# A change to a kernel

A Trainium2 kernel in Tile for eight cores. Each change is traced through the code before it is run; then its result is given, and at the end why.

## The inputs

From the reference program:

~~~python
kernel_name = 'mk_prb_d1_jaxref_r8_2254c7'
~~~

The reference program's inputs, by name, type and shape, before any split over the cores:

~~~text
L0_attn_x: bfloat16 [2, 1024, 512]
L0_attn_wq_a: bfloat16 [192, 512]
L0_attn_q_norm_w: bfloat16 [192]
L0_attn_wq_b: bfloat16 [6144, 192]
L0_attn_wkv_a: bfloat16 [128, 512]
L0_attn_kv_norm_w: bfloat16 [64]
L0_attn_wkv_b: bfloat16 [8192, 64]
L0_attn_wo: bfloat16 [512, 4096]
L0_ffn_w12: bfloat16 [1024, 512]
L0_ffn_b12: bfloat16 [1024]
L0_ffn_w3: bfloat16 [512, 512]
L0_ffn_b3: bfloat16 [512]
~~~

## The kernel

This version passes the check below.

~~~python
from collections import deque
import numpy as np
import ml_dtypes
import concourse.bass as bass
from concourse import mybir
BF = mybir.dt.bfloat16
F16 = mybir.dt.float16
F32 = mybir.dt.float32
AF = mybir.ActivationFunctionType
ALU = mybir.AluOpType
ET = mybir.EngineType
G8 = [list(range(8))]
C8 = ("core_a", "core_b", "hbm")
def input_shard_spec():
    return {
        "L0_attn_x": ("core_a", None, None),
        "L0_attn_wq_b": (C8, None),
        "L0_attn_wkv_b": (C8, None),
        "L0_attn_wo": (None, C8),
        "L0_ffn_w12": (C8, None),
        "L0_ffn_w3": (C8, None),
    }
def _tables():
    bf = ml_dtypes.bfloat16
    ident = np.eye(128, dtype=np.float32)
    perm = np.zeros((128, 128), np.float32)
    for hh in range(2):
        for i in range(32):
            for two in range(2):
                perm[hh * 64 + 2 * i + two, hh * 64 + two * 32 + i] = 1
    const = np.concatenate([ident, perm], axis=1).astype(bf)
    freqs = (1.0 / 10000.0 ** (np.arange(0, 64, 2, dtype=np.float32) / np.float32(64))).astype(np.float32)
    tabk = np.zeros((4, 128, 128), np.float32)
    tabq = np.zeros((4, 128, 512), np.float32)
    mask = np.zeros((4, 128, 128), np.float32)
    p = np.arange(128)
    for j in range(4):
        tok = 4 * np.arange(256) + j
        ang = (tok[None, :].astype(np.float32) * freqs[p % 32][:, None]).astype(np.float32)
        sign = np.where((p % 64) < 32, 1.0, -1.0)[:, None]
        tabq[j, :, 0:256] = np.cos(ang)
        tabq[j, :, 256:512] = np.sin(ang) * sign
        for i in range(2):
            t = (512 * i + 4 * p + j)[:, None].astype(np.float32)
            a = (t * freqs[None, :]).astype(np.float32)
            tabk[j, :, 32 * i:32 * i + 32] = np.cos(a)
            tabk[j, :, 64 + 32 * i:96 + 32 * i] = np.sin(a)
        key = 4 * (p % 32) + p // 32
        ok = (key[:, None] <= (4 * np.arange(32) + j)[None, :]).astype(np.float32)
        mask[j] = np.tile(ok, (1, 4))
    return const, tabk, tabq.astype(np.float16), mask.astype(bf)
def kernel(tc, ins, outs):
    nc = tc.nc
    out = outs[0]
    x = ins["L0_attn_x"]
    const_np, tabk_np, tabq_np, mask_np = _tables()
    const_d = nc.inline_tensor(const_np, name="const_tab")
    tabk_d = nc.inline_tensor(tabk_np, name="ropek_tab")
    tabq_d = nc.inline_tensor(tabq_np, name="ropeq_tab")
    mask_d = nc.inline_tensor(mask_np, name="mask_tab")
    with (
        tc.sbuf_pool(name="sb", bufs=1) as sb,
        tc.sbuf_pool(name="wk", bufs=2) as wk,
        tc.sbuf_pool(name="pt", bufs=6) as pt,
        tc.psum_pool(name="ps", bufs=1) as ps,
    ):
        def S_tile(shape, dt, name):
            return ps.tile(shape, dt, tag="S", bufs=3, name=name)
        def M_tile(shape, dt, name):
            return ps.tile(shape, dt, tag="M", bufs=2, name=name)
        W1all = sb.tile([96, 2, 8, 512], BF, name="W1all")
        kall = sb.tile([128, 8, 256], BF, name="kall")
        fall = sb.tile([128, 8, 768], BF, name="fall")
        oall = sb.tile([128, 2, 8, 512], BF, name="oall")
        og = sb.tile([128, 2, 8, 512], BF, name="og")
        def row(ap):
            return ap.rearrange("j p f -> p (j f)")
        cst = sb.tile([128, 256], BF, name="cst")
        wqn = sb.tile([128, 4, 192], BF, name="wqn")
        wkvb = sb.tile([128, 8, 64], BF, name="wkvb")
        wqp = sb.tile([128, 2, 192], BF, name="wqp")
        wkva = sb.tile([128, 512], BF, name="wkva")
        wqa = sb.tile([96, 2, 512], BF, name="wqa")
        w12 = sb.tile([128, 512], BF, name="w12")
        w3 = sb.tile([64, 512], BF, name="w3")
        xq = sb.tile([128, 2, 512], BF, name="xq")
        tabk = sb.tile([128, 128], F32, name="tabk")
        tabq = sb.tile([128, 512], F16, name="tabq")
        mask = sb.tile([128, 128], BF, name="mask")
        wo = sb.tile([128, 4, 512], BF, name="wo")
        kvw = sb.tile([128, 64], BF, name="kvw")
        b3 = sb.tile([128, 512], BF, name="b3")
        qnw_b = sb.tile([96, 2], BF, name="qnw_b")
        b12_b = sb.tile([128, 8], BF, name="b12_b")
        wqb = ins["L0_attn_wq_b"].rearrange("(h d) k -> d h k", h=4)
        man = tc.manual_schedule(engines={ET.PE, ET.Activation, ET.DVE, ET.Pool, ET.SP})
        col = tc.collective(replica_groups=G8, shared_outs=[W1all[:], kall[:], fall[:], oall[:], og[:]], sems=8, stream="w")
        ident, perm_p = cst[:, 0:128], cst[:, 128:256]
        mhalf = sb.tile([128, 4], F32, name="mhalf")
        Cv = sb.tile([128, 8, 65], BF, name="Cv")
        def rstd_of(dst, var, eps, mul, n):
            t = wk.tile([128, n], F32, tag="rs_t", name="rs_t")
            nc.vector.tensor_scalar(out=t[:], in0=var, scalar1=mul, scalar2=eps, op0=ALU.mult, op1=ALU.add)
            nc.gpsimd.tensor_tensor(out=dst, in0=t[:], in1=mhalf[:, 0:n], op=ALU.pow)
        with man, col as cc:
            j_sp = nc.sync.partition_id() % 4
            b_dve = nc.vector.partition_id() // 4
            nc.gpsimd.memset(mhalf[:], -0.5)
            nc.gpsimd.memset(Cv[:, :, 64:65], 1.0)
            xs = x[0].rearrange("(i p j) h -> p i j h", p=128, j=4)
            nc.scalar.dma_start(out=cst[:], in_=const_d[:, :])
            nc.scalar.dma_start(out=wkva[:], in_=ins["L0_attn_wkv_a"][:, :])
            nc.scalar.dma_start(out=wqn[:], in_=wqb[0:128])
            nc.sync.dma_start(out=xq[:], in_=xs[:, :, bass.ds(j_sp, 1), :].rearrange("p i j h -> p i (j h)"))
            nc.scalar.dma_start(out=wkvb[:], in_=ins["L0_attn_wkv_b"].rearrange("(h d) c -> d h c", d=128))
            for hh in range(2):
                nc.scalar.dma_start(out=wqp[64 * hh:64 * hh + 64], in_=wqb[128:192, hh::2, :])
            nc.sync.dma_start(out=tabk[:], in_=row(tabk_d[bass.ds(j_sp, 1), :, :]))
            nc.sync.dma_start(out=kvw[:], in_=ins["L0_attn_kv_norm_w"].rearrange("(o c) -> o c", o=1).to_broadcast([128, 64]))
            nc.sync.dma_start(out=wqa[:], in_=ins["L0_attn_wq_a"].rearrange("(k p) h -> p k h", p=96))
            nc.sync.dma_start(out=qnw_b[:], in_=ins["L0_attn_q_norm_w"].rearrange("(k p) -> p k", p=96))
            nc.sync.dma_start(out=tabq[:], in_=row(tabq_d[bass.ds(j_sp, 1), :, :]))
            nc.sync.dma_start(out=w12[:], in_=ins["L0_ffn_w12"][:, :])
            nc.sync.dma_start(out=w3[:], in_=ins["L0_ffn_w3"][:, :])
            nc.sync.dma_start(out=mask[:], in_=row(mask_d[bass.ds(j_sp, 1), :, :]))
            nc.sync.dma_start(out=wo[:], in_=ins["L0_attn_wo"].rearrange("(n p) d -> p n d", p=128))
            nc.sync.dma_start(out=b12_b[:], in_=ins["L0_ffn_b12"].rearrange("(r p) -> p r", p=128))
            nc.sync.dma_start(out=b3[:], in_=ins["L0_ffn_b3"].rearrange("(o c) -> o c", o=1).to_broadcast([128, 512]))
            s_w1, s_k, s_f, s_o, s_g = cc.sems[0:2], cc.sems[2], cc.sems[3], cc.sems[4:6], cc.sems[6:8]
            def send(dst, src, sem):
                inc = cc.remote_dma_broadcast_einops(dst, src, remote_sem=sem, repeat="R p f -> S p R f")
                cc.wait_inc(sem, inc, acquire=[dst])
            def bank(tag, shape, dt, name):
                return ps.tile(shape, dt, tag=tag, bufs=1, name=name)
            warm = sb.tile([128, 4], F32, name="warm")
            nc.scalar.activation(out=warm[:], in_=mhalf[:], func=AF.Exp)
            st = sb.tile([128, 2, 6], F32, name="st")
            mv = sb.tile([128, 2, 2], F32, name="mv")
            for i in range(2):
                nc.vector.bn_stats(out=st[:, i, :], in_=xq[:, i, :])
                nc.vector.bn_aggr(out=mv[:, i, :], in_=st[:, i, :])
            rs = sb.tile([128, 2], F32, name="rs")
            rstd_of(rs[:], mv[:, :, 1], 1e-5, 1.0, 2)
            xn = sb.tile([128, 2, 512], BF, name="xn")
            for i in range(2):
                nc.vector.tensor_scalar(out=xn[:, i, :], in0=xq[:, i, :], scalar1=mv[:, i, 0:1], scalar2=rs[:, i:i + 1],
                                        op0=ALU.subtract, op1=ALU.mult)
            wkvaT = sb.tile([128, 4, 128], BF, name="wkvaT")
            pst = S_tile([128, 4, 128], BF, "wkvaT_ps")
            for kc in range(4):
                nc.tensor.transpose(pst[:, kc, :], wkva[:, 128 * kc:128 * kc + 128], ident)
            nc.scalar.copy(out=wkvaT[:], in_=pst[:])
            W1 = sb.tile([96, 2, 2, 2, 128], BF, name="W1")
            qcps = S_tile([96, 2, 2, 2, 64], F32, "qc_ps")
            for p in range(2):
                for kh in range(2):
                    for hh in range(2):
                        h = 2 * p + hh
                        nc.tensor.matmul(qcps[:, p, kh, 1 - hh, :], wqn[:, h, 96 * kh:96 * kh + 96], wkvb[:, 2 * h, :],
                                         start=True, stop=True)
            peps = S_tile([96, 2, 2, 128], BF, "pe_ps")
            for p in range(2):
                for kh in range(2):
                    nc.tensor.transpose(peps[:, p, kh, :], wqp[:, p, 96 * kh:96 * kh + 96], perm_p)
            def w1_evict(p):
                nc.scalar.copy(out=W1[:, p, 0], in_=qcps[:, p].rearrange("a k h c -> a k (h c)"))
                nc.scalar.copy(out=W1[:, p, 1], in_=peps[:, p])
            def w1_send(p):
                send(W1all[:, p], W1[:, p].rearrange("a t k c -> a (t k c)"), s_w1[p])
            w1_evict(0)
            w1_send(0)
            xT = sb.tile([128, 4, 256], BF, name="xT")
            for i in range(2):
                pst = M_tile([128, 4, 128], BF, "xT_ps")
                for kc in range(4):
                    nc.tensor.transpose(pst[:, kc, :], xn[:, i, 128 * kc:128 * kc + 128], ident)
                if i == 0:
                    nc.scalar.copy(out=xT[:, :, 0:128], in_=pst[:])
                else:
                    nc.vector.tensor_copy(out=xT[:, :, 128:256], in_=pst[:])
            wqaT = sb.tile([128, 4, 192], BF, name="wqaT")
            pst = bank("acc", [128, 4, 192], BF, "wqaT_ps")
            for kc in range(4):
                for kh in range(2):
                    nc.tensor.transpose(pst[:, kc, 96 * kh:96 * kh + 96], wqa[:, kh, 128 * kc:128 * kc + 128], ident[0:96, 0:96])
            nc.scalar.copy(out=wqaT[:], in_=pst[:])
            kvps = bank("pv0", [128, 2, 128], F32, "kv_ps")
            for i in range(2):
                for kc in range(4):
                    nc.tensor.matmul(kvps[:, i, :], xT[:, kc, 128 * i:128 * i + 128], wkvaT[:, kc, :], start=kc == 0, stop=kc == 3)
            ssq = sb.tile([128, 2], F32, name="kssq")
            junk = sb.tile([128, 192], F32, name="junk")
            for i in range(2):
                nc.scalar.activation(out=junk[:, 0:64], in_=kvps[:, i, 0:64], func=AF.Square, accum_out=ssq[:, i:i + 1])
            kcat = sb.tile([128, 2, 128], BF, name="kcat")
            kpay = sb.tile([128, 256], BF, name="kpay")
            pe = kvps[:, :, 64:128].rearrange("p i (f two) -> p two i f", two=2)
            ck = tabk[:, 0:64].rearrange("p (i f) -> p i f", i=2)
            sk = tabk[:, 64:128].rearrange("p (i f) -> p i f", i=2)
            rt = sb.tile([128, 4, 2, 32], F32, name="rt")
            nc.vector.tensor_tensor(out=rt[:, 0], in0=pe[:, 0], in1=ck, op=ALU.mult)
            nc.vector.tensor_tensor(out=rt[:, 1], in0=pe[:, 1], in1=sk, op=ALU.mult)
            krs = sb.tile([128, 2], F32, name="krs")
            rstd_of(krs[:], ssq[:], 1e-6, 1.0 / 64, 2)
            nc.vector.tensor_tensor(out=rt[:, 2], in0=pe[:, 0], in1=sk, op=ALU.mult)
            nc.vector.tensor_tensor(out=rt[:, 3], in0=pe[:, 1], in1=ck, op=ALU.mult)
            nc.vector.tensor_tensor(out=kcat[:, :, 0:32], in0=rt[:, 0], in1=rt[:, 1], op=ALU.subtract)
            nc.vector.tensor_tensor(out=kcat[:, :, 32:64], in0=rt[:, 2], in1=rt[:, 3], op=ALU.add)
            kTps = S_tile([128, 256], BF, "kT_ps")
            for i in range(2):
                nc.vector.scalar_tensor_tensor(out=kcat[:, i, 64:128], in0=kvps[:, i, 0:64], scalar=krs[:, i:i + 1], in1=kvw[:],
                                               op0=ALU.mult, op1=ALU.mult)
            qaps = bank("pv1", [128, 2, 192], F32, "qa_ps")
            for i in range(2):
                for kc in range(4):
                    nc.tensor.matmul(qaps[:, i, :], xT[:, kc, 128 * i:128 * i + 128], wqaT[:, kc, :], start=kc == 0, stop=kc == 3)
            for i in range(2):
                nc.tensor.transpose(kTps[:, 128 * i:128 * i + 128], kcat[:, i, :], ident)
            nc.vector.tensor_copy(out=kpay[:], in_=kTps[:])
            send(kall[:], kpay[:], s_k)
            qssq = sb.tile([128, 2], F32, name="qssq")
            for i in range(2):
                nc.scalar.activation(out=junk[:], in_=qaps[:, i, :], func=AF.Square, accum_out=qssq[:, i:i + 1])
            w1_evict(1)
            qrs = sb.tile([128, 2], F32, name="qrs")
            rstd_of(qrs[:], qssq[:], 1e-6, 1.0 / 192, 2)
            w1_send(1)
            qan = sb.tile([128, 2, 192], BF, name="qan")
            for i in range(2):
                nc.vector.tensor_scalar(out=qan[:, i, :], in0=qaps[:, i, :], scalar1=qrs[:, i:i + 1], scalar2=None, op0=ALU.mult)
            qnw = sb.tile([96, 2], F32, name="qnw")
            nc.vector.tensor_copy(out=qnw[:], in_=qnw_b[:])
            qaT = sb.tile([96, 2, 256], BF, name="qaT")
            qTps = S_tile([96, 2, 256], BF, "qT_ps")
            fpay = sb.tile([128, 768], BF, name="fpay")
            pst = bank("acc", [128, 768], BF, "f_ps")
            for kc in range(4):
                nc.tensor.transpose(pst[:, 128 * kc:128 * kc + 128], w12[:, 128 * kc:128 * kc + 128], ident)
            for mc in range(4):
                nc.tensor.transpose(pst[:, 512 + 64 * mc:576 + 64 * mc], w3[:, 128 * mc:128 * mc + 128], ident[0:64, 0:64])
            nc.scalar.copy(out=fpay[:], in_=pst[:])
            for kh in range(2):
                for i in range(2):
                    nc.tensor.transpose(qTps[:, kh, 128 * i:128 * i + 128], qan[:, i, 96 * kh:96 * kh + 96], ident)
                nc.vector.tensor_scalar(out=qaT[:, kh, :], in0=qTps[:, kh, :], scalar1=qnw[:, kh:kh + 1], scalar2=None, op0=ALU.mult)
            QAs = [sb.tile([128, 8, 4, 32], BF, name=f"QA{s}") for s in range(4)]
            QBs = [sb.tile([128, 8, 4, 32], BF, name=f"QB{s}") for s in range(4)]
            cosq = tabq[:, 0:256].unsqueeze(1).to_broadcast([128, 2, 256])
            sinq = tabq[:, 256:512].unsqueeze(1).to_broadcast([128, 2, 256])
            def qproj(sp, half):
                p, u = sp // 2, sp % 2
                QA, QB = QAs[sp], QBs[sp]
                pss = []
                for ty in (1, 0):
                    pq = M_tile([128, 2, 256], F32, f"q{ty}_ps")
                    for rr in range(2):
                        r = 4 * u + 2 * half + rr
                        for kh in range(2):
                            nc.tensor.matmul(pq[:, rr, :], W1all[:, p, r, ty * 256 + kh * 128:ty * 256 + kh * 128 + 128],
                                             qaT[:, kh, :], start=kh == 0, stop=kh == 1)
                    pss.append(pq)
                pqpe, pqc = pss
                def qv(t, lo):
                    return t[lo:lo + 64, :, 2 * half:2 * half + 2, :].rearrange("p g h m -> p h g m")
                def sv(t, lo):
                    return t[lo:lo + 64].rearrange("p h (g m) -> p h g m", m=32)
                raw = wk.tile([128, 2, 256], BF, tag="raw", name="raw")
                t1 = wk.tile([128, 2, 256], BF, tag="t1", name="t1")
                t2 = wk.tile([128, 2, 256], BF, tag="t2", name="t2")
                nc.vector.tensor_copy(out=raw[:], in_=pqpe[:])
                for a in range(4):
                    b = a ^ 1
                    eng = nc.vector if a < 2 else nc.gpsimd
                    eng.tensor_tensor(out=t2[32 * a:32 * a + 32], in0=raw[32 * b:32 * b + 32], in1=sinq[32 * b:32 * b + 32], op=ALU.mult)
                nc.scalar.copy(out=qv(QB, 0), in_=sv(pqc, 0))
                nc.scalar.copy(out=qv(QA, 64), in_=sv(pqc, 64))
                nc.vector.tensor_tensor(out=t1[:], in0=raw[:], in1=cosq, op=ALU.mult)
                nc.vector.tensor_tensor(out=qv(QA, 0), in0=sv(t1, 0), in1=sv(t2, 0), op=ALU.add)
                nc.vector.tensor_tensor(out=qv(QB, 64), in0=sv(t1, 64), in1=sv(t2, 64), op=ALU.add)
            def send_f():
                send(fall[:], fpay[:], s_f)
            def send_o(p):
                send(oall[:, p], opay[:, p, :], s_o[p])
            send_f()
            qproj(0, 0)
            qproj(0, 1)
            KA = sb.tile([128, 8, 4, 32], BF, name="KA")
            KB = sb.tile([128, 8, 4, 32], BF, name="KB")
            def ksel(lo):
                return kall[lo:lo + 64, bass.ds(b_dve * 4, 4), :].rearrange("p j (k m) -> p j k m", m=32)
            def kdst(K, lo):
                return K[lo:lo + 64].rearrange("p k j m -> p j k m")
            nc.vector.tensor_copy(out=KA[:].rearrange("p k j m -> p j k m"),
                                  in_=kall[:, bass.ds(b_dve * 4, 4), :].rearrange("p j (k m) -> p j k m", m=32))
            nc.vector.tensor_copy(out=kdst(KB, 0), in_=ksel(64))
            nc.vector.tensor_copy(out=kdst(KB, 64), in_=ksel(0))
            KAf = KA[:].rearrange("p k j m -> p k (j m)")
            KBf = KB[:].rearrange("p k j m -> p k (j m)")
            cps = bank("acc", [128, 8, 64], BF, "c_ps")
            for k in range(8):
                nc.tensor.transpose(cps[:, k, :], KBf[0:64, k, :], ident[0:64, 0:64])
            nc.vector.tensor_copy(out=Cv[:, :, 0:64], in_=cps[:])
            woT = sb.tile([128, 4, 512], BF, name="woT")
            opay = sb.tile([128, 2, 512], BF, name="opay")
            def wo_trans(hp):
                pst = M_tile([128, 2, 512], BF, "wo_ps")
                for hh in range(2):
                    h = 2 * hp + hh
                    for nb in range(4):
                        nc.tensor.transpose(pst[:, hh, 128 * nb:128 * nb + 128], wo[:, nb, 128 * h:128 * h + 128], ident)
                nc.vector.tensor_copy(out=woT[:, 2 * hp:2 * hp + 2, :], in_=pst[:])
            def wo_absorb(p):
                pso = M_tile([128, 512], F32, "ov_ps")
                for hh in range(2):
                    h = 2 * p + hh
                    nc.tensor.matmul(pso[64 * hh:64 * hh + 64, :], wkvb[:, 2 * h + 1, :], woT[:, h, :], start=True, stop=True)
                nc.vector.tensor_copy(out=opay[:, p, :], in_=pso[:])
                send_o(p)
            b12 = sb.tile([128, 8], F32, name="b12")
            b12h = sb.tile([128, 8], F32, name="b12h")
            xb = sb.tile([128, 2, 512], F32, name="xb")
            x4 = sb.tile([128, 4, 256], BF, name="x4")
            osb = sb.tile([128, 2, 512], BF, name="osb")
            rall = sb.tile([128, 2, 8, 4], F32, name="rall")
            scale = 1.0 / float(np.sqrt(np.float32(192.0)))
            def small_prep():
                nc.gpsimd.tensor_copy(out=b12[:], in_=b12_b[:])
                nc.gpsimd.tensor_scalar(out=b12h[:], in0=b12_b[:], scalar1=0.5, scalar2=None, op0=ALU.mult)
                for i in range(2):
                    nc.gpsimd.tensor_tensor(out=xb[:, i, :], in0=xq[:, i, :], in1=b3[:], op=ALU.add)
            def ffn1(m):
                pf = M_tile([128, 2, 256], F32, "f12_ps")
                for t in range(2):
                    for kc in range(4):
                        nc.tensor.matmul(pf[:, t, :], fall[:, 4 * t + m, 128 * kc:128 * kc + 128], xT[:, kc, :],
                                         start=kc == 0, stop=kc == 3)
                th = wk.tile([128, 256], F32, tag="th", name="th")
                a = wk.tile([128, 256], F32, tag="fa", name="fa")
                v = wk.tile([128, 256], F32, tag="fv", name="fv")
                nc.scalar.activation(out=th[:], in_=pf[:, 0, :], func=AF.Tanh, scale=0.5, bias=b12h[:, m:m + 1])
                nc.vector.tensor_scalar(out=a[:], in0=pf[:, 0, :], scalar1=b12[:, m:m + 1], scalar2=0.5, op0=ALU.add, op1=ALU.mult)
                nc.vector.scalar_tensor_tensor(out=v[:], in0=pf[:, 1, :], scalar=b12[:, 4 + m:5 + m], in1=a[:], op0=ALU.add, op1=ALU.mult)
                nc.vector.scalar_tensor_tensor(out=x4[:, m, :], in0=th[:], scalar=1.0, in1=v[:], op0=ALU.add, op1=ALU.mult)
            accs = {}
            def ffn2(tb):
                accs[tb] = ps.tile([128, 512], F32, tag="acc", bufs=1, name=f"acc{tb}")
                for mc in range(4):
                    nc.tensor.matmul(accs[tb][:], x4[:, mc, 128 * tb:128 * tb + 128], fall[:, :, 512 + 64 * mc:576 + 64 * mc],
                                     start=mc == 0, stop=False, skip_group_check=True)
            OTs = {}
            def otrans(tb, sp, On):
                tp = M_tile([128, 4, 128], BF, "oT_ps")
                for g in range(4):
                    nc.tensor.transpose(tp[:, g, :], On[:, g, :], ident)
                OT = wk.tile([128, 4, 4, 32], BF, tag="OT", bufs=5, name="OT")
                nc.vector.tensor_copy(out=OT[:], in_=tp[:].rearrange("p g (h m) -> p h g m", h=4))
                OTs[tb, sp] = OT
            def oproj(tb, sp):
                p, u = sp // 2, sp % 2
                OT = OTs[tb, sp]
                for h in range(4):
                    nc.tensor.matmul(accs[tb][:], OT[:, h].rearrange("p g m -> p (g m)"), oall[:, p, 4 * u + h, :],
                                     start=False, stop=(sp == 3 and h == 3), skip_group_check=True)
            ov = out.rearrange("b (i p j) h -> i p b (j h)", p=128, j=4)
            def ship(tb):
                nc.vector.tensor_tensor(out=osb[:, tb, :], in0=accs[tb][:], in1=xb[:, tb, :], op=ALU.add)
                send(og[:, tb], osb[:, tb, :], s_g[tb])
                nc.sync.dma_start(out=ov[tb], in_=og[:, tb].rearrange("p (b j) f -> p b (j f)", b=2))
            def chunk_list(tb):
                o = 4 * tb
                ch = [[(s, o + g, o + g) for g in range(4)] for s in (0, 1)]
                for k in range(o):
                    ch += [[(s, k, o + g) for g in range(4)] for s in (0, 1)]
                for s in (0, 1):
                    ch.append([(s, o, o + 1), (s, o, o + 2), (s, o, o + 3), (s, o + 2, o + 3)])
                ch.append([(s, o + 1, o + g) for s in (0, 1) for g in (2, 3)])
                return ch
            steps, pvseq = [], []
            for tb in (1, 0):
                for sp in range(4):
                    ch = chunk_list(tb)
                    first = len(steps)
                    steps += [(tb, sp, c, ch[c]) for c in range(len(ch))]
                    pvseq += [first + c for c in range(2, len(ch))] + [first, first + 1]
            last_of = {}
            for k in pvseq:
                last_of[steps[k][0], steps[k][1]] = k
            Ptiles, pvt, fillers = {}, {}, deque()
            def emit_S(n):
                tb, sp, c, ch = steps[n]
                Q = (QAs[sp], QBs[sp])
                sps = S_tile([128, 512], F32, "s_ps")
                i = 0
                while i < 4:
                    e = i
                    while e < 3 and ch[e + 1][:2] == ch[i][:2] and ch[e + 1][2] == ch[e][2] + 1:
                        e += 1
                    s, k, g0 = ch[i]
                    w = e - i + 1
                    nc.tensor.matmul(sps[:, 128 * i:128 * (i + w)], (KAf, KBf)[s][:, k, :],
                                     Q[s][:, g0:g0 + w].rearrange("p g h m -> p (g h m)"), start=True, stop=True)
                    i = e + 1
                P = pt.tile([128, 4, 128], BF, tag="Pd" if c < 2 else "P", bufs=4 if c < 2 else 6, name="P")
                nc.scalar.activation(out=P[:].rearrange("p u f -> p (u f)"), in_=sps[:], func=AF.Exp, scale=scale)
                if c < 2:
                    nc.gpsimd.tensor_tensor(out=P[:], in0=P[:], in1=mask[:].unsqueeze(1).to_broadcast([128, 4, 128]), op=ALU.mult)
                Ptiles[n] = P
            def emit_PV(n):
                tb, sp, c, ch = steps[n]
                if (tb, sp) not in pvt:
                    pvt[tb, sp] = [ps.tile([128, 512], F32, tag=f"pv{s}", bufs=1, name=f"pv{s}") for s in range(2)]
                    pvt[tb, sp].append([0, 0])
                total = sum(1 for t in steps if t[0] == tb and t[1] == sp for (s, k, g) in t[3] if s == 0)
                P = Ptiles.pop(n)
                for i, (s, k, g) in enumerate(ch):
                    cnt = pvt[tb, sp][2]
                    gg = g % 4
                    nc.tensor.matmul(pvt[tb, sp][s][:, gg * 65:gg * 65 + 65], P[:, i, :], Cv[:, k, :],
                                     start=cnt[s] == 0, stop=cnt[s] == total - 1, skip_group_check=True)
                    cnt[s] += 1
                if n == last_of[tb, sp]:
                    On = wk.tile([128, 4, 128], BF, tag="On", name="On")
                    for s in range(2):
                        pvv = pvt[tb, sp][s][:, 0:260].rearrange("p (g c) -> p g c", c=65)
                        rv = rall[:, tb, 2 * sp + s, :]
                        nc.vector.reciprocal(out=rv, in_=pvv[:, :, 64])
                        nc.vector.tensor_tensor(out=On[:, :, 64 * s:64 * s + 64], in0=pvv[:, :, 0:64],
                                                in1=rv.unsqueeze(2).to_broadcast([128, 4, 64]), op=ALU.mult)
                    after_set(tb, sp, On)
            now = [0]
            def push(cost, fn, *args, at=0):
                fillers.append((at, cost, lambda: fn(*args)))
            def after_set(tb, sp, On):
                push(300, otrans, tb, sp, On, at=now[0] + 2)
                if tb == 1 and sp == 1:
                    push(1050, ffn2, 1)
                    push(1050, oproj, 1, 0)
                if tb == 1 and sp >= 1 or tb == 0:
                    push(1050, oproj, tb, sp, at=now[0] + 4)
                if sp == 3:
                    push(100, ship, tb, at=now[0] + 4)
                    if tb == 1:
                        push(1050, ffn2, 0)
            for sp in (1, 2, 3):
                push(1060, qproj, sp, 0)
                push(1060, qproj, sp, 1)
                if sp == 1:
                    push(530, wo_trans, 0)
                    push(530, wo_absorb, 0)
                    push(530, wo_trans, 1)
                    push(530, wo_absorb, 1)
                    push(0, small_prep)
            for m in range(4):
                push(1050, ffn1, m, at=14)
            credit = 0
            n_steps = len(steps)
            for i in range(n_steps + 4):
                now[0] = i
                if i < n_steps:
                    emit_S(i)
                if i >= 4:
                    emit_PV(pvseq[i - 4])
                credit = min(credit + 420, 900)
                while fillers and fillers[0][0] <= i and credit > 0:
                    _, cost, fn = fillers.popleft()
                    credit -= cost
                    fn()
            while fillers:
                fillers.popleft()[2]()
~~~

## The check

Each version is built for the chip and then run in the instruction-level simulator with its race detector on. The run must end, and the outputs must be finite and agree with the reference within bounds. A version can fail by a data race, a semaphore race, a deadlock, NaN or inf, wrong values, a read of memory that it has not written, or a refusal by the build. The simulator fills memory that was never written with NaN and refuses most reads of bytes that still belong to an earlier tile. Tile gives a tile its slot at its first write; tiles of one tag take their slots in the order in which the code first writes them, while other ready work may be reordered; a deadlock over slots is found when the kernel is built. The race detector takes semaphore waits and drains, with what follows from them, as order. Queue order serves between TensorE's matmuls and transposes, except in the row-tile case below; on another engine it does not order a compute instruction's write after an earlier compute instruction's read, whatever the distance. It also counts as data races, when nothing orders them, two engines on one PSUM bank and 32-partition quadrant, reads included; two matmuls from different row tiles of one tiling mode into one bank and quadrant; and two Pool instructions in which different Q7 cores both read or both write the same 16 partitions, the cores being counted from each operand's start partition. A wait on an engine's compute instruction covers its earlier compute instructions. Most reads of SBUF or PSUM bytes last written under another tensor's name are refused, padding included.

## Change 1, to the kernel above

~~~diff
--- before.py
+++ after.py
@@ -28,7 +28,9 @@
         for i in range(32):
             for two in range(2):
                 perm[hh * 64 + 2 * i + two, hh * 64 + two * 32 + i] = 1
-    const = np.concatenate([ident, perm], axis=1).astype(bf)
+    swap = np.zeros((128, 128), np.float32)
+    swap[np.arange(128) ^ 32, np.arange(128)] = 1
+    const = np.concatenate([ident, perm, swap], axis=1).astype(bf)
     freqs = (1.0 / 10000.0 ** (np.arange(0, 64, 2, dtype=np.float32) / np.float32(64))).astype(np.float32)
     tabk = np.zeros((4, 128, 128), np.float32)
     tabq = np.zeros((4, 128, 512), np.float32)
@@ -37,7 +39,7 @@
     for j in range(4):
         tok = 4 * np.arange(256) + j
         ang = (tok[None, :].astype(np.float32) * freqs[p % 32][:, None]).astype(np.float32)
-        sign = np.where((p % 64) < 32, 1.0, -1.0)[:, None]
+        sign = np.where((p % 64) < 32, -1.0, 1.0)[:, None]
         tabq[j, :, 0:256] = np.cos(ang)
         tabq[j, :, 256:512] = np.sin(ang) * sign
         for i in range(2):
@@ -75,10 +77,10 @@
         og = sb.tile([128, 2, 8, 512], BF, name="og")
         def row(ap):
             return ap.rearrange("j p f -> p (j f)")
-        cst = sb.tile([128, 256], BF, name="cst")
+        cst = sb.tile([128, 384], BF, name="cst")
         wqn = sb.tile([128, 4, 192], BF, name="wqn")
         wkvb = sb.tile([128, 8, 64], BF, name="wkvb")
-        wqp = sb.tile([128, 2, 192], BF, name="wqp")
+        wqp = sb.tile([64, 4, 192], BF, name="wqp")
         wkva = sb.tile([128, 512], BF, name="wkva")
         wqa = sb.tile([96, 2, 512], BF, name="wqa")
         w12 = sb.tile([128, 512], BF, name="w12")
@@ -95,17 +97,20 @@
         wqb = ins["L0_attn_wq_b"].rearrange("(h d) k -> d h k", h=4)
         man = tc.manual_schedule(engines={ET.PE, ET.Activation, ET.DVE, ET.Pool, ET.SP})
         col = tc.collective(replica_groups=G8, shared_outs=[W1all[:], kall[:], fall[:], oall[:], og[:]], sems=8, stream="w")
-        ident, perm_p = cst[:, 0:128], cst[:, 128:256]
-        mhalf = sb.tile([128, 4], F32, name="mhalf")
+        ident, perm_p, perm_s = cst[:, 0:128], cst[:, 128:256], cst[:, 256:384]
+        epsq = sb.tile([128, 2], F32, name="epsq")
+        wd = sb.tile([128, 512], BF, name="wd")
         Cv = sb.tile([128, 8, 65], BF, name="Cv")
         def rstd_of(dst, var, eps, mul, n):
             t = wk.tile([128, n], F32, tag="rs_t", name="rs_t")
-            nc.vector.tensor_scalar(out=t[:], in0=var, scalar1=mul, scalar2=eps, op0=ALU.mult, op1=ALU.add)
-            nc.gpsimd.tensor_tensor(out=dst, in0=t[:], in1=mhalf[:, 0:n], op=ALU.pow)
+            nc.scalar.activation(out=t[:], in_=var, func=AF.Ln, scale=mul, bias=epsq[:, eps:eps + 1])
+            nc.scalar.activation(out=dst, in_=t[:], func=AF.Exp, scale=-0.5)
         with man, col as cc:
             j_sp = nc.sync.partition_id() % 4
             b_dve = nc.vector.partition_id() // 4
-            nc.gpsimd.memset(mhalf[:], -0.5)
+            nc.gpsimd.memset(wd[:], 0.0)
+            nc.gpsimd.memset(epsq[:, 0:1], 1e-5)
+            nc.gpsimd.memset(epsq[:, 1:2], 1e-6)
             nc.gpsimd.memset(Cv[:, :, 64:65], 1.0)
             xs = x[0].rearrange("(i p j) h -> p i j h", p=128, j=4)
             nc.scalar.dma_start(out=cst[:], in_=const_d[:, :])
@@ -113,34 +118,40 @@
             nc.scalar.dma_start(out=wqn[:], in_=wqb[0:128])
             nc.sync.dma_start(out=xq[:], in_=xs[:, :, bass.ds(j_sp, 1), :].rearrange("p i j h -> p i (j h)"))
             nc.scalar.dma_start(out=wkvb[:], in_=ins["L0_attn_wkv_b"].rearrange("(h d) c -> d h c", d=128))
-            for hh in range(2):
-                nc.scalar.dma_start(out=wqp[64 * hh:64 * hh + 64], in_=wqb[128:192, hh::2, :])
+            nc.scalar.dma_start(out=wqa[:], in_=ins["L0_attn_wq_a"].rearrange("(k p) h -> p k h", p=96))
+            nc.scalar.dma_start(out=wqp[:], in_=wqb[128:192])
             nc.sync.dma_start(out=tabk[:], in_=row(tabk_d[bass.ds(j_sp, 1), :, :]))
             nc.sync.dma_start(out=kvw[:], in_=ins["L0_attn_kv_norm_w"].rearrange("(o c) -> o c", o=1).to_broadcast([128, 64]))
-            nc.sync.dma_start(out=wqa[:], in_=ins["L0_attn_wq_a"].rearrange("(k p) h -> p k h", p=96))
             nc.sync.dma_start(out=qnw_b[:], in_=ins["L0_attn_q_norm_w"].rearrange("(k p) -> p k", p=96))
             nc.sync.dma_start(out=tabq[:], in_=row(tabq_d[bass.ds(j_sp, 1), :, :]))
+            nc.sync.dma_start(out=mask[:], in_=row(mask_d[bass.ds(j_sp, 1), :, :]))
             nc.sync.dma_start(out=w12[:], in_=ins["L0_ffn_w12"][:, :])
             nc.sync.dma_start(out=w3[:], in_=ins["L0_ffn_w3"][:, :])
-            nc.sync.dma_start(out=mask[:], in_=row(mask_d[bass.ds(j_sp, 1), :, :]))
-            nc.sync.dma_start(out=wo[:], in_=ins["L0_attn_wo"].rearrange("(n p) d -> p n d", p=128))
-            nc.sync.dma_start(out=b12_b[:], in_=ins["L0_ffn_b12"].rearrange("(r p) -> p r", p=128))
-            nc.sync.dma_start(out=b3[:], in_=ins["L0_ffn_b3"].rearrange("(o c) -> o c", o=1).to_broadcast([128, 512]))
+            def late_loads():
+                nc.vector.tensor_copy(out=wo[0:1, 0, 0:1], in_=kpay[0:1, 0:1])
+                nc.sync.dma_start(out=wo[:], in_=ins["L0_attn_wo"].rearrange("(n p) d -> p n d", p=128))
+                nc.sync.dma_start(out=b12_b[:], in_=ins["L0_ffn_b12"].rearrange("(r p) -> p r", p=128))
+                nc.sync.dma_start(out=b3[:], in_=ins["L0_ffn_b3"].rearrange("(o c) -> o c", o=1).to_broadcast([128, 512]))
             s_w1, s_k, s_f, s_o, s_g = cc.sems[0:2], cc.sems[2], cc.sems[3], cc.sems[4:6], cc.sems[6:8]
             def send(dst, src, sem):
                 inc = cc.remote_dma_broadcast_einops(dst, src, remote_sem=sem, repeat="R p f -> S p R f")
                 cc.wait_inc(sem, inc, acquire=[dst])
             def bank(tag, shape, dt, name):
                 return ps.tile(shape, dt, tag=tag, bufs=1, name=name)
-            warm = sb.tile([128, 4], F32, name="warm")
-            nc.scalar.activation(out=warm[:], in_=mhalf[:], func=AF.Exp)
+            warm = sb.tile([128, 2], F32, name="warm")
+            nc.scalar.activation(out=warm[:], in_=epsq[:], func=AF.Ln)
+            wps = bank("pv1", [128, 512], F32, "wps")
+            def spin(n, w=512):
+                for _ in range(n):
+                    nc.tensor.matmul(wps[:, 0:w], wd[:, 0:128], wd[:, 0:w], start=True, stop=True)
+            spin(6)
             st = sb.tile([128, 2, 6], F32, name="st")
             mv = sb.tile([128, 2, 2], F32, name="mv")
             for i in range(2):
                 nc.vector.bn_stats(out=st[:, i, :], in_=xq[:, i, :])
                 nc.vector.bn_aggr(out=mv[:, i, :], in_=st[:, i, :])
             rs = sb.tile([128, 2], F32, name="rs")
-            rstd_of(rs[:], mv[:, :, 1], 1e-5, 1.0, 2)
+            rstd_of(rs[:], mv[:, :, 1], 0, 1.0, 2)
             xn = sb.tile([128, 2, 512], BF, name="xn")
             for i in range(2):
                 nc.vector.tensor_scalar(out=xn[:, i, :], in0=xq[:, i, :], scalar1=mv[:, i, 0:1], scalar2=rs[:, i:i + 1],
@@ -151,6 +162,9 @@
                 nc.tensor.transpose(pst[:, kc, :], wkva[:, 128 * kc:128 * kc + 128], ident)
             nc.scalar.copy(out=wkvaT[:], in_=pst[:])
             W1 = sb.tile([96, 2, 2, 2, 128], BF, name="W1")
+            spin(3)
+            wqaT = sb.tile([128, 4, 192], BF, name="wqaT")
+            pst = bank("acc", [128, 4, 192], BF, "wqaT_ps")
             qcps = S_tile([96, 2, 2, 2, 64], F32, "qc_ps")
             for p in range(2):
                 for kh in range(2):
@@ -158,33 +172,30 @@
                         h = 2 * p + hh
                         nc.tensor.matmul(qcps[:, p, kh, 1 - hh, :], wqn[:, h, 96 * kh:96 * kh + 96], wkvb[:, 2 * h, :],
                                          start=True, stop=True)
-            peps = S_tile([96, 2, 2, 128], BF, "pe_ps")
-            for p in range(2):
-                for kh in range(2):
-                    nc.tensor.transpose(peps[:, p, kh, :], wqp[:, p, 96 * kh:96 * kh + 96], perm_p)
-            def w1_evict(p):
-                nc.scalar.copy(out=W1[:, p, 0], in_=qcps[:, p].rearrange("a k h c -> a k (h c)"))
-                nc.scalar.copy(out=W1[:, p, 1], in_=peps[:, p])
-            def w1_send(p):
-                send(W1all[:, p], W1[:, p].rearrange("a t k c -> a (t k c)"), s_w1[p])
-            w1_evict(0)
-            w1_send(0)
-            xT = sb.tile([128, 4, 256], BF, name="xT")
-            for i in range(2):
-                pst = M_tile([128, 4, 128], BF, "xT_ps")
-                for kc in range(4):
-                    nc.tensor.transpose(pst[:, kc, :], xn[:, i, 128 * kc:128 * kc + 128], ident)
-                if i == 0:
-                    nc.scalar.copy(out=xT[:, :, 0:128], in_=pst[:])
-                else:
-                    nc.vector.tensor_copy(out=xT[:, :, 128:256], in_=pst[:])
-            wqaT = sb.tile([128, 4, 192], BF, name="wqaT")
-            pst = bank("acc", [128, 4, 192], BF, "wqaT_ps")
+            spin(2, 256)
             for kc in range(4):
                 for kh in range(2):
                     nc.tensor.transpose(pst[:, kc, 96 * kh:96 * kh + 96], wqa[:, kh, 128 * kc:128 * kc + 128], ident[0:96, 0:96])
-            nc.scalar.copy(out=wqaT[:], in_=pst[:])
+            peps = S_tile([96, 2, 2, 2, 64], BF, "pe_ps")
+            for h in range(4):
+                for kh in range(2):
+                    nc.tensor.transpose(peps[:, h // 2, kh, h % 2, :], wqp[:, h, 96 * kh:96 * kh + 96], perm_p[0:64, 0:64])
+            def w1_send(p):
+                send(W1all[:, p], W1[:, p].rearrange("a t k c -> a (t k c)"), s_w1[p])
+            xT = sb.tile([128, 4, 256], BF, name="xT")
+            for i in range(2):
+                px = M_tile([128, 4, 128], BF, "xT_ps")
+                for kc in range(4):
+                    nc.tensor.transpose(px[:, kc, :], xn[:, i, 128 * kc:128 * kc + 128], ident)
+                if i == 0:
+                    nc.scalar.copy(out=xT[:, :, 0:128], in_=px[:])
+                else:
+                    nc.vector.tensor_copy(out=xT[:, :, 128:256], in_=px[:])
+            nc.scalar.copy(out=W1[:, :, 0].rearrange("a p k c -> a p (k c)"), in_=qcps[:].rearrange("a p k h c -> a p (k h c)"))
+            nc.vector.tensor_copy(out=W1[:, 0, 1], in_=peps[:, 0].rearrange("a k h c -> a k (h c)"))
+            w1_send(0)
             kvps = bank("pv0", [128, 2, 128], F32, "kv_ps")
+            spin(2)
             for i in range(2):
                 for kc in range(4):
                     nc.tensor.matmul(kvps[:, i, :], xT[:, kc, 128 * i:128 * i + 128], wkvaT[:, kc, :], start=kc == 0, stop=kc == 3)
@@ -201,7 +212,7 @@
             nc.vector.tensor_tensor(out=rt[:, 0], in0=pe[:, 0], in1=ck, op=ALU.mult)
             nc.vector.tensor_tensor(out=rt[:, 1], in0=pe[:, 1], in1=sk, op=ALU.mult)
             krs = sb.tile([128, 2], F32, name="krs")
-            rstd_of(krs[:], ssq[:], 1e-6, 1.0 / 64, 2)
+            rstd_of(krs[:], ssq[:], 1, 1.0 / 64, 2)
             nc.vector.tensor_tensor(out=rt[:, 2], in0=pe[:, 0], in1=sk, op=ALU.mult)
             nc.vector.tensor_tensor(out=rt[:, 3], in0=pe[:, 1], in1=ck, op=ALU.mult)
             nc.vector.tensor_tensor(out=kcat[:, :, 0:32], in0=rt[:, 0], in1=rt[:, 1], op=ALU.subtract)
@@ -210,39 +221,44 @@
             for i in range(2):
                 nc.vector.scalar_tensor_tensor(out=kcat[:, i, 64:128], in0=kvps[:, i, 0:64], scalar=krs[:, i:i + 1], in1=kvw[:],
                                                op0=ALU.mult, op1=ALU.mult)
-            qaps = bank("pv1", [128, 2, 192], F32, "qa_ps")
+            nc.scalar.copy(out=wqaT[:], in_=pst[:])
+            qaps = S_tile([128, 2, 192], F32, "qa_ps")
             for i in range(2):
                 for kc in range(4):
                     nc.tensor.matmul(qaps[:, i, :], xT[:, kc, 128 * i:128 * i + 128], wqaT[:, kc, :], start=kc == 0, stop=kc == 3)
+            spin(1)
             for i in range(2):
                 nc.tensor.transpose(kTps[:, 128 * i:128 * i + 128], kcat[:, i, :], ident)
             nc.vector.tensor_copy(out=kpay[:], in_=kTps[:])
             send(kall[:], kpay[:], s_k)
+            late_loads()
+            nc.vector.tensor_copy(out=W1[:, 1, 1], in_=peps[:, 1].rearrange("a k h c -> a k (h c)"))
+            w1_send(1)
             qssq = sb.tile([128, 2], F32, name="qssq")
             for i in range(2):
                 nc.scalar.activation(out=junk[:], in_=qaps[:, i, :], func=AF.Square, accum_out=qssq[:, i:i + 1])
-            w1_evict(1)
             qrs = sb.tile([128, 2], F32, name="qrs")
-            rstd_of(qrs[:], qssq[:], 1e-6, 1.0 / 192, 2)
-            w1_send(1)
+            rstd_of(qrs[:], qssq[:], 1, 1.0 / 192, 2)
             qan = sb.tile([128, 2, 192], BF, name="qan")
-            for i in range(2):
-                nc.vector.tensor_scalar(out=qan[:, i, :], in0=qaps[:, i, :], scalar1=qrs[:, i:i + 1], scalar2=None, op0=ALU.mult)
+            nc.vector.tensor_scalar(out=qan[:, 0, :], in0=qaps[:, 0, :], scalar1=qrs[:, 0:1], scalar2=None, op0=ALU.mult)
+            nc.scalar.activation(out=qan[:, 1, :], in_=qaps[:, 1, :], func=AF.Copy, scale=qrs[:, 1:2])
             qnw = sb.tile([96, 2], F32, name="qnw")
             nc.vector.tensor_copy(out=qnw[:], in_=qnw_b[:])
             qaT = sb.tile([96, 2, 256], BF, name="qaT")
-            qTps = S_tile([96, 2, 256], BF, "qT_ps")
             fpay = sb.tile([128, 768], BF, name="fpay")
             pst = bank("acc", [128, 768], BF, "f_ps")
             for kc in range(4):
                 nc.tensor.transpose(pst[:, 128 * kc:128 * kc + 128], w12[:, 128 * kc:128 * kc + 128], ident)
             for mc in range(4):
                 nc.tensor.transpose(pst[:, 512 + 64 * mc:576 + 64 * mc], w3[:, 128 * mc:128 * mc + 128], ident[0:64, 0:64])
-            nc.scalar.copy(out=fpay[:], in_=pst[:])
+            qTps = [S_tile([96, 256], BF, f"qT_ps{kh}") for kh in range(2)]
             for kh in range(2):
                 for i in range(2):
-                    nc.tensor.transpose(qTps[:, kh, 128 * i:128 * i + 128], qan[:, i, 96 * kh:96 * kh + 96], ident)
-                nc.vector.tensor_scalar(out=qaT[:, kh, :], in0=qTps[:, kh, :], scalar1=qnw[:, kh:kh + 1], scalar2=None, op0=ALU.mult)
+                    nc.tensor.transpose(qTps[kh][:, 128 * i:128 * i + 128], qan[:, i, 96 * kh:96 * kh + 96], ident)
+            spin(2)
+            nc.vector.tensor_scalar(out=qaT[:, 0, :], in0=qTps[0][:], scalar1=qnw[:, 0:1], scalar2=None, op0=ALU.mult)
+            nc.scalar.activation(out=qaT[:, 1, :], in_=qTps[1][:], func=AF.Copy, scale=qnw[:, 1:2])
+            nc.scalar.copy(out=fpay[:], in_=pst[:])
             QAs = [sb.tile([128, 8, 4, 32], BF, name=f"QA{s}") for s in range(4)]
             QBs = [sb.tile([128, 8, 4, 32], BF, name=f"QB{s}") for s in range(4)]
             cosq = tabq[:, 0:256].unsqueeze(1).to_broadcast([128, 2, 256])
@@ -264,19 +280,41 @@
                     return t[lo:lo + 64, :, 2 * half:2 * half + 2, :].rearrange("p g h m -> p h g m")
                 def sv(t, lo):
                     return t[lo:lo + 64].rearrange("p h (g m) -> p h g m", m=32)
-                raw = wk.tile([128, 2, 256], BF, tag="raw", name="raw")
-                t1 = wk.tile([128, 2, 256], BF, tag="t1", name="t1")
-                t2 = wk.tile([128, 2, 256], BF, tag="t2", name="t2")
-                nc.vector.tensor_copy(out=raw[:], in_=pqpe[:])
-                for a in range(4):
-                    b = a ^ 1
-                    eng = nc.vector if a < 2 else nc.gpsimd
-                    eng.tensor_tensor(out=t2[32 * a:32 * a + 32], in0=raw[32 * b:32 * b + 32], in1=sinq[32 * b:32 * b + 32], op=ALU.mult)
+                raw = wk.tile([128, 2, 256], BF, tag="raw", bufs=6, name="raw")
+                t1 = wk.tile([128, 2, 256], BF, tag="t1", bufs=6, name="t1")
+                if sp == 0:
+                    swp = ps.tile([128, 2, 256], F32, tag=("pv0", "acc")[half], bufs=1, name="sw_ps")
+                    nc.scalar.copy(out=raw[:], in_=pqpe[:])
+                    nc.tensor.matmul(swp[:].rearrange("p r f -> p (r f)"), perm_s, raw[:].rearrange("p r f -> p (r f)"), start=True, stop=True)
+                else:
+                    swp = wk.tile([128, 2, 256], BF, tag="swp", bufs=6, name="swp")
+                    nc.vector.tensor_copy(out=raw[:], in_=pqpe[:])
+                    for a in range(4):
+                        b = a ^ 1
+                        nc.sync.dma_start(out=swp[32 * a:32 * a + 32], in_=raw[32 * b:32 * b + 32])
+                nc.vector.tensor_tensor(out=t1[:], in0=raw[:], in1=cosq, op=ALU.mult)
                 nc.scalar.copy(out=qv(QB, 0), in_=sv(pqc, 0))
                 nc.scalar.copy(out=qv(QA, 64), in_=sv(pqc, 64))
-                nc.vector.tensor_tensor(out=t1[:], in0=raw[:], in1=cosq, op=ALU.mult)
-                nc.vector.tensor_tensor(out=qv(QA, 0), in0=sv(t1, 0), in1=sv(t2, 0), op=ALU.add)
-                nc.vector.tensor_tensor(out=qv(QB, 64), in0=sv(t1, 64), in1=sv(t2, 64), op=ALU.add)
+                def finish():
+                    t2 = wk.tile([128, 2, 256], BF, tag="t2", name="t2")
+                    nc.vector.tensor_tensor(out=t2[:], in0=swp[:], in1=sinq, op=ALU.mult)
+                    nc.vector.tensor_tensor(out=qv(QA, 0), in0=sv(t1, 0), in1=sv(t2, 0), op=ALU.add)
+                    nc.vector.tensor_tensor(out=qv(QB, 64), in0=sv(t1, 64), in1=sv(t2, 64), op=ALU.add)
+                if sp == 0:
+                    finish()
+                else:
+                    push(0, finish, at=now[0] + 7)
+            fillers = deque()
+            now = [0]
+            def push(cost, fn, *args, at=0):
+                fillers.append((at, cost, lambda: fn(*args), fn.__name__ in ("ffn2", "oproj", "ship")))
+            def next_filler(step):
+                blocked = False
+                for f in fillers:
+                    if f[0] <= step and not (f[3] and blocked):
+                        return f
+                    blocked = blocked or f[3]
+                return None
             def send_f():
                 send(fall[:], fpay[:], s_f)
             def send_o(p):
@@ -317,7 +355,7 @@
                 nc.vector.tensor_copy(out=opay[:, p, :], in_=pso[:])
                 send_o(p)
             b12 = sb.tile([128, 8], F32, name="b12")
-            b12h = sb.tile([128, 8], F32, name="b12h")
+            b12n = sb.tile([128, 8], F32, name="b12n")
             xb = sb.tile([128, 2, 512], F32, name="xb")
             x4 = sb.tile([128, 4, 256], BF, name="x4")
             osb = sb.tile([128, 2, 512], BF, name="osb")
@@ -325,7 +363,7 @@
             scale = 1.0 / float(np.sqrt(np.float32(192.0)))
             def small_prep():
                 nc.gpsimd.tensor_copy(out=b12[:], in_=b12_b[:])
-                nc.gpsimd.tensor_scalar(out=b12h[:], in0=b12_b[:], scalar1=0.5, scalar2=None, op0=ALU.mult)
+                nc.gpsimd.tensor_scalar(out=b12n[:], in0=b12_b[:], scalar1=-1.0, scalar2=None, op0=ALU.mult)
                 for i in range(2):
                     nc.gpsimd.tensor_tensor(out=xb[:, i, :], in0=xq[:, i, :], in1=b3[:], op=ALU.add)
             def ffn1(m):
@@ -334,13 +372,12 @@
                     for kc in range(4):
                         nc.tensor.matmul(pf[:, t, :], fall[:, 4 * t + m, 128 * kc:128 * kc + 128], xT[:, kc, :],
                                          start=kc == 0, stop=kc == 3)
-                th = wk.tile([128, 256], F32, tag="th", name="th")
+                e = wk.tile([128, 256], F32, tag="fe", name="fe")
                 a = wk.tile([128, 256], F32, tag="fa", name="fa")
-                v = wk.tile([128, 256], F32, tag="fv", name="fv")
-                nc.scalar.activation(out=th[:], in_=pf[:, 0, :], func=AF.Tanh, scale=0.5, bias=b12h[:, m:m + 1])
-                nc.vector.tensor_scalar(out=a[:], in0=pf[:, 0, :], scalar1=b12[:, m:m + 1], scalar2=0.5, op0=ALU.add, op1=ALU.mult)
-                nc.vector.scalar_tensor_tensor(out=v[:], in0=pf[:, 1, :], scalar=b12[:, 4 + m:5 + m], in1=a[:], op0=ALU.add, op1=ALU.mult)
-                nc.vector.scalar_tensor_tensor(out=x4[:, m, :], in0=th[:], scalar=1.0, in1=v[:], op0=ALU.add, op1=ALU.mult)
+                nc.scalar.activation(out=e[:], in_=pf[:, 0, :], func=AF.Exp, scale=-1.0, bias=b12n[:, m:m + 1])
+                nc.vector.tensor_scalar(out=e[:], in0=e[:], scalar1=1e30, scalar2=1.0, op0=ALU.min, op1=ALU.add)
+                nc.vector.scalar_tensor_tensor(out=a[:], in0=pf[:, 0, :], scalar=b12[:, m:m + 1], in1=e[:], op0=ALU.add, op1=ALU.divide)
+                nc.vector.scalar_tensor_tensor(out=x4[:, m, :], in0=pf[:, 1, :], scalar=b12[:, 4 + m:5 + m], in1=a[:], op0=ALU.add, op1=ALU.mult)
             accs = {}
             def ffn2(tb):
                 accs[tb] = ps.tile([128, 512], F32, tag="acc", bufs=1, name=f"acc{tb}")
@@ -385,7 +422,7 @@
             last_of = {}
             for k in pvseq:
                 last_of[steps[k][0], steps[k][1]] = k
-            Ptiles, pvt, fillers = {}, {}, deque()
+            Ptiles, pvt = {}, {}
             def emit_S(n):
                 tb, sp, c, ch = steps[n]
                 Q = (QAs[sp], QBs[sp])
@@ -427,9 +464,6 @@
                         nc.vector.tensor_tensor(out=On[:, :, 64 * s:64 * s + 64], in0=pvv[:, :, 0:64],
                                                 in1=rv.unsqueeze(2).to_broadcast([128, 4, 64]), op=ALU.mult)
                     after_set(tb, sp, On)
-            now = [0]
-            def push(cost, fn, *args, at=0):
-                fillers.append((at, cost, lambda: fn(*args)))
             def after_set(tb, sp, On):
                 push(300, otrans, tb, sp, On, at=now[0] + 2)
                 if tb == 1 and sp == 1:
@@ -461,9 +495,12 @@
                 if i >= 4:
                     emit_PV(pvseq[i - 4])
                 credit = min(credit + 420, 900)
-                while fillers and fillers[0][0] <= i and credit > 0:
-                    _, cost, fn = fillers.popleft()
-                    credit -= cost
-                    fn()
+                while credit > 0:
+                    f = next_filler(i)
+                    if f is None:
+                        break
+                    fillers.remove(f)
+                    credit -= f[1]
+                    f[2]()
             while fillers:
                 fillers.popleft()[2]()
~~~

### Trace

1. The hunks in order.
 - `const` gains a `swap` block, the sine sign flips, `cst` becomes [128, 384], and `wqp` becomes [64, 4, 192].
 - `rstd_of` becomes Ln then Exp on ScalarE with bias column `epsq`; `mhalf` goes and `wd` arrives.
 - Loads: `wqa` moves to the scalar queue and `mask` moves earlier. `wo`, `b12_b` and `b3` move into `late_loads`, behind a one-element write of `wo`.
 - `spin` writes `wps` under tag `pv1`, so `qaps` moves to tag `S`.
 - W1 eviction is split between ScalarE and VectorE. `qTps` becomes two S tiles. `qan` and `qaT` halves go to ScalarE.
 - `qproj`: set 0 swaps through a matmul into `pv0`/`acc`; sets 1 to 3 swap by four DMAs into `swp`, with `finish` pushed to the filler queue. `raw`, `t1` and `swp` get 6 slots.
 - `next_filler` replaces the head-only test. `ffn1` uses Exp and divide.

2. Rotary sign. Before, `t2` block a was `raw[b]*sinq[b]` with b = a^1, so block 0 had sign -1. Now `swp` block 0 is raw block 1, multiplied by `sinq` block 0, whose new sign is -1. Blocks 1, 2 and 3 give +1, -1, +1, as before. `swap[j ^ 32, j] = 1` used as the stationary operand gives out[m] = raw[m^32]. The values agree.

3. Layout of W1. `wqp[:, h]` is transposed with `perm_p[0:64, 0:64]`, the hh = 0 block, into `peps[:, h // 2, kh, h % 2, :]`. Flattened (k, h, c), this has the 2 x 128 order of `W1[:, p, 1]`. `qcps` is 2*2*2*64*4 = 2048 bytes, one bank, and its combined copy has [96, 2, 256] on both sides. `pst` still names `wqaT_ps` at the late copy, because the xT loop now uses `px`.

4. Tag `S`, three slots. First writes run wkvaT_ps, qc_ps, pe_ps, qa_ps, kT_ps, qT_ps0, qT_ps1. qa_ps takes wkvaT's slot after its ScalarE copy, and kT_ps takes qc_ps's after the W1 copy. qT_ps0 needs pe_ps or kT_ps released; `W1[:, 1, 1]` and `kpay` are VectorE copies that do not depend on the qT transposes. Could the late wqaT copy block PE? Its ScalarE predecessors need only `kvps`, which PE has already issued. No cycle appears.

5. Banks. Tag `pv0` holds kv_ps, then sw_ps for half 0, then the PV tile. Tag `acc` holds wqaT_ps, f_ps, sw_ps for half 1, c_ps, then the `ffn2` accumulators. Tag `pv1` holds wps, then the PV tile. The total stays 3+2+3 = 8. Both engines read the `qaps` bank for `qan`; these are accesses to one tile, where dependencies are kept per bank. The Trainium skill says reads against reads collide too, and this tracking is what keeps them apart.

6. Late loads. `wo[0:1, 0, 0:1]` is written from `kpay`, then the DMA overwrites all of `wo` as a tracked write after write. `wo`, `b12_b` and `b3` are first read by fillers in the step loop, later in the code. The new `epsq` columns and `wd` are filled by memsets before use.

7. Wk slots. Sets 1 to 3 make six `raw`, `t1` and `swp` tiles. Set 0's two `raw`/`t1` pairs are finished inline, so their slots come free. `t2` is allocated inside `finish`. Slots do not run out.

8. Is each `finish` emitted before the first score matmul that reads its set? `finish` alone writes `qv(QA, 0)` and `qv(QB, 64)`, that is QA partitions 0 to 63 and QB partitions 64 to 127. `emit_S` reads all 128 partitions of `Q[s][:, g0:g0 + w]`. `chunk_list(1)` has 2 + 8 + 2 + 1 = 13 chunks, so set 1 begins at step 13, set 2 at 26 and set 3 at 39.

9. The queue starts as qproj(1,0), qproj(1,1), wo_trans, wo_absorb, wo_trans, wo_absorb, small_prep, qproj(2,0), qproj(2,1), qproj(3,0), qproj(3,1), then four ffn1 at 14. `push` appends, so a `finish` goes to the tail. `next_filler` returns the first eligible entry from the head.
 - i=0: credit 420, qproj(1,0), -640; `finish` appended, at 7.
 - i=1: -220. i=2: 200, qproj(1,1), -860; `finish` at 9.
 - i=3: -440. i=4: -20. i=5: 400, wo_trans, -130.
 - i=6: 290, wo_absorb, -240. i=7: 180, wo_trans, -350.
 - i=8: 70, wo_absorb, -460. i=9: -40.
 - i=10: 380, small_prep costs 0, then qproj(2,0), -680.
 - i=11: -260. i=12: 160, qproj(2,1), -900.
 - i=13: `emit_S(13)` comes before any filler of that step.

10. Could something lift a `finish` past the others? It is eligible from step 7, but at each pick an entry nearer the head is eligible with at = 0. The flag in `f[3]` only holds back ffn2, oproj and ship. The cost of 0 does not help, because the scan goes by position. `after_set` first runs at i = 16, when the pvseq index is 12. So at step 13 neither set 1 `finish` has been emitted.

11. `emit_S(13)` is (tb 1, sp 1, c 0) with chunks (0, 4, 4) to (0, 4, 7), one matmul of `KAf[:, 4, :]` against `QAs[1][:, 4:8]` over 128 partitions. ScalarE has filled partitions 64 to 127 through `qv(QA, 64)`, so the tile has its slot. Nothing has written partitions 0 to 63. Dependencies follow code order, so the later `finish` becomes a write after this read and cannot supply it. At i=15 the head is qproj(3,0), so the lag continues.

12. Remaining places. In `ffn1`, clamping `e` at 1e30 before the add keeps the divisor finite, and x/(1+exp(-x)) equals the old tanh form. `fillers.remove(f)` finds its tuple by its own lambda. Growth in SBUF is about 15 KiB, against large tiles adding to well under 208 KiB.

13. The finding of step 11 holds on every schedule: it is fixed by code order. The score matmul of step 13 should read 64 partitions of `QA1` that were never written. NaN would follow in its scores, but the unwritten read is met first. The forecast is a failure by a read of unwritten memory.

Verdict before the run: it reads memory that it has not written, or goes out of bounds (chance of passing: 4 in 100).

### Result

The version read memory that it had not written, or went out of bounds.

~~~text
concourse.bass_interp.WorkerFailure: Worker process crashed during simulation: 1 (exit code 1), 2 (exit code 1), 3 (exit code 1), 4 (exit code 1), 5 (exit code 1), 6 (exit code 1), 7 (exit code 1), 8 (exit code 1)
Worker 1 raised RuntimeError: Attempt to read data for sbuf tensor QA1_327 (id: 56) accessed memory that's partially uninitialized
(The other workers' errors are in this exception's `raised`, and on stderr.)
~~~

## Trying a fix

Steps 9 to 11 found this: `QA1_327` is `QAs[1]`, partially uninitialized because `emit_S(13)` precedes both set 1 `finish` fillers, which alone write partitions 0 to 63. Placing each `finish` at the queue's head keeps its seven-step delay and covers sets 2 and 3.

~~~diff
--- before.py
+++ after.py
@@ -304,5 +304,5 @@
                     finish()
                 else:
-                    push(0, finish, at=now[0] + 7)
+                    fillers.appendleft((now[0] + 7, 0, finish, False))
             fillers = deque()
             now = [0]
~~~

By the credit count, set 1 finishes at steps 7 and 10, set 2 at 17 and 20, set 3 at 22 and 25, before the score reads at 13, 26 and 39. The zero cost leaves the other fillers' timing intact, and their OT and On slots suffice. The code after step 13, including the new `ffn1`, has not been exercised, so a hidden race or value fault remains the main risk. Chance of passing: 83 in 100.

The patched version stopped with an error in the simulator.

~~~text
concourse.bass_interp.WorkerFailure: Worker process crashed during simulation: 2 (exit code 1), 3 (exit code 1), 5 (exit code 1), 6 (exit code 1), 7 (exit code 1), 8 (exit code 1)
Worker 2 raised NotImplementedError: DVE TensorScalarPtr wait:S[DVE_88]>=67 out=[dt.float32@fa_771_set:[[256, 128], [1, 256]]] in=[dt.float32@f12_ps_761_set:[[512, 128], [1, 256]], dt.float32@b12_397_set:[[8, 128], [1, 1]], dt.float32@fe_770_set:[[256, 128], [1, 256]]] op0=AluOpType.add reverse0=False op1=AluOpType.divide reverse1=False apply_transpose=False is_tensor_scalar_addr=False is_scalar_tensor_tensor=True is_tensor_tensor_scan=False negate_second_output=False  update:S[DVE_88]++1 layer=timed_kernel: divide has no VectorE implementation on trn2 (neuron-cc rejects it); use GpSimd
(The other workers' errors are in this exception's `raised`, and on stderr.)
~~~

### A second try, on top of the first

The first fault is gone: no unwritten read of `QA1` is reported, and another fault that it hid now shows. The message names a VectorE instruction with output `fa`, inputs `f12_ps`, `b12` and `fe`, op0 add and op1 divide, and says that divide has no VectorE implementation on trn2. That is the `scalar_tensor_tensor` that change 1 put into `ffn1` with `op1=ALU.divide`, the only divide in the kernel. The message suggests GpSimd, but `pf` lies in PSUM, which the Trainium skill's PSUM page closes to GpSimd. A repair on VectorE has to supply (pf + b12) / e from operations VectorE has. `nc.vector.reciprocal` already serves the softmax denominators, so it is applied to `e` in place, after which the same instruction multiplies by it. The clamp at 1e30 keeps the reciprocal a normal fp32 number.

~~~diff
--- before.py
+++ after.py
@@ -377,5 +377,6 @@
                 nc.scalar.activation(out=e[:], in_=pf[:, 0, :], func=AF.Exp, scale=-1.0, bias=b12n[:, m:m + 1])
                 nc.vector.tensor_scalar(out=e[:], in0=e[:], scalar1=1e30, scalar2=1.0, op0=ALU.min, op1=ALU.add)
-                nc.vector.scalar_tensor_tensor(out=a[:], in0=pf[:, 0, :], scalar=b12[:, m:m + 1], in1=e[:], op0=ALU.add, op1=ALU.divide)
+                nc.vector.reciprocal(out=e[:], in_=e[:])
+                nc.vector.scalar_tensor_tensor(out=a[:], in0=pf[:, 0, :], scalar=b12[:, m:m + 1], in1=e[:], op0=ALU.add, op1=ALU.mult)
                 nc.vector.scalar_tensor_tensor(out=x4[:, m, :], in0=pf[:, 1, :], scalar=b12[:, 4 + m:5 + m], in1=a[:], op0=ALU.add, op1=ALU.mult)
             accs = {}
~~~

Both operations already occur on VectorE in this kernel, and the product equals x / (1 + exp(-x)) up to rounding well below the bf16 of `x4`. The in-place reciprocal follows the in-place clamp before it, adds no tile and has its dependency tracked, so no space or slot count changes. What remains is code after the first `ffn1` that has not run, whose filler order keeps `otrans` ahead of its `oproj`. Chance of passing: 86 in 100.

The patched version passed the check.

The passing run confirms that every score read of `QA` and `QB` follows its `finish` and that the replacement arithmetic agrees with the reference within bounds. Both patches cure their faults without undoing a part of the change: each `finish` keeps its `now[0] + 7` gate and the sigmoid stays on Exp. The final patched version was not run on a chip.

## Why change 1 failed

The writes of the bytes that a matmul reads must come before that read in code order; the code and the first message give this rule. Before the change, `qproj` wrote both halves inline. The second rule is the run's: the operation `divide` has no VectorE implementation on trn2, and before the change `ffn1` used Tanh with adds and multiplies. A chip would be harmed by the first fault: the score matmul precedes the writes and would use stale bytes (not run).

The trace in hindsight. The forecast was right, by the true cause. Step 9's credit walk decided it, with step 10.

Step 4 is false in "Its ScalarE predecessors need only `kvps`": the xT copy needs `px` and the W1 copy needs `qcps` as well; all were written by PE earlier, so no cycle follows. Step 11 is false in the chunks: `(s, o + g, o + g)` gives (0, 4, 4), (0, 5, 5), (0, 6, 6) and (0, 7, 7), so the differing key indices make four matmuls, not one; each still reads the unwritten partitions, so the finding stands. Step 12's "about 15 KiB" recounts to 14 KiB before padding. Step 12 also checked the algebra of `ffn1` but not whether VectorE implements `divide`, and so missed the second fault.

The first run settles that the version builds without a slot deadlock. It does not itself show the sign, W1 layout or bank reasoning right; the patched version keeps those lines and passes.

To carry over. When the write of a tile moves from inline code into a credit-limited filler queue, run the queue by hand, with its append position and credit, up to the first step that reads the tile. A cost of 0 or a due step does not by itself bring the filler out in time. When a formula is rewritten, check that the engine has each new operation as well as that the algebra agrees.
